# A change to a kernel

A Trainium2 kernel in raw Bass. Each change is traced through the code before it is run; then its result is given, and at the end why.

## The inputs

The reference program's inputs, by name, type and shape:

~~~text
x: float32 [16, 100, 256]
ctx_768: float32 [16, 361, 192]
mask_BxS2_bk0: bool [16, 361]
g_xattn: float32 [4]
g_ffn: float32 [4]
L0_xattn_ln_x_g: float32 [192]
L0_xattn_ln_x_b: float32 [192]
L0_xattn_ln_l_g: float32 [256]
L0_xattn_ln_l_b: float32 [256]
L0_xattn_qn_g: float32 [64]
L0_xattn_kn_g: float32 [64]
L0_xattn_Wq: float32 [256, 256]
L0_xattn_Wkv: float32 [512, 192]
L0_xattn_Wlkv: float32 [512, 256]
L0_xattn_Wo: float32 [256, 256]
L0_xattn_bo: float32 [256]
L0_ffn_router_w: float32 [256, 8]
L0_ffn_router_b: float32 [8]
L0_ffn_w1: float32 [8, 256, 2048]
L0_ffn_b1: float32 [8, 2048]
L0_ffn_w2: float32 [8, 1024, 256]
L0_ffn_b2: float32 [8, 256]
L1_xattn_Wq: float32 [256, 512]
L1_xattn_Wk: float32 [192, 512]
L1_xattn_Wv: float32 [192, 512]
L1_xattn_Wo: float32 [512, 256]
L1_xattn_bo: float32 [256]
L1_ffn_Ws1: float32 [256, 128]
L1_ffn_Ws2: float32 [128, 256]
L1_ffn_W1: float32 [8, 256, 128]
L1_ffn_W2: float32 [8, 128, 256]
L1_ffn_Wr: float32 [256, 8]
L2_xattn_Wq: float32 [256, 256]
L2_xattn_Wk: float32 [256, 192]
L2_xattn_Wv: float32 [256, 192]
L2_xattn_Wo: float32 [256, 256]
L2_xattn_bo: float32 [256]
L2_ffn_gate_w: float32 [8, 256]
L2_ffn_weight: float32 [8, 256, 256]
L3_xattn_ln1_g: float32 [256]
L3_xattn_ln1_b: float32 [256]
L3_xattn_ln2_g: float32 [192]
L3_xattn_ln2_b: float32 [192]
L3_xattn_Wq: float32 [256, 256]
L3_xattn_bq: float32 [256]
L3_xattn_Wk: float32 [192, 256]
L3_xattn_bk: float32 [256]
L3_xattn_Wv: float32 [192, 256]
L3_xattn_bv: float32 [256]
L3_xattn_Wo: float32 [256, 256]
L3_xattn_bo: float32 [256]
L3_ffn_slot_init: float32 [64, 256]
L3_ffn_w1: float32 [512, 128]
L3_ffn_b1: float32 [128]
L3_ffn_w2: float32 [128, 64]
L3_ffn_b2: float32 [64]
L3_ffn_tau: float32 [1]
L3_ffn_Wih: float32 [768, 256]
L3_ffn_Whh: float32 [768, 256]
L3_ffn_bih: float32 [768]
L3_ffn_bhh: float32 [768]
L3_ffn_wq: float32 [256, 64]
L3_ffn_bq: float32 [64]
L3_ffn_wk: float32 [256, 64]
L3_ffn_bk: float32 [64]
L3_ffn_wv: float32 [256, 256]
L3_ffn_bv: float32 [256]
L3_ffn_ln_g: float32 [256]
L3_ffn_ln_b: float32 [256]
L3_ffn_wvp: float32 [256, 256]
L3_ffn_bvp: float32 [256]
L3_ffn_wo: float32 [256, 256]
L3_ffn_bo: float32 [256]
~~~

## The kernel

This version passes the check below. Parts that the changes do not touch are left out, as marked.

~~~python
from contextlib import ExitStack
import concourse.bass as bass
from concourse import mybir
ALU = mybir.AluOpType
ACT = mybir.ActivationFunctionType
F32 = mybir.dt.float32
U8 = mybir.dt.uint8
U32 = mybir.dt.uint32
I32 = mybir.dt.int32
AXX = mybir.AxisListType.X
B, T, D = 16, 100, 256
NC, DC = 361, 192
P = 128
# ... lines 14 to 16 left out
HALF = DC // 2
CW = (HALF, HALF)
# ... lines 19 to 31 left out
STEPS = tuple(sum(len(g) for g in gs) for gs in GROUPS)
# ... lines 33 to 37 left out
E1, HID1 = 8, 128
E2 = 8
NS, TOPS, DQ = 64, 8, 64
BY_CHUNK = (4, 3, 0, 1, 2)
# ... lines 42 to 48 stand in the diff
    def __getattr__(self, name):
        return self.by_name[name]
def signals(nc, ctx, phase, names):
    return Named(**{n: ctx.enter_context(nc.semaphore(f"{phase}_{n}")) for n in names.split()})
class Signal:
    def __init__(self, sem, before):
        self.sem, self.before = sem, before
def raised_by_attention(L):
    H, own_ctx = HEADS[L], L in (0, 3)
    per_batch = {"ln_ctx": 10 * own_ctx, "rstd_ctx": own_ctx, "ln_x": 4 * NORMS[L], "rstd_x": NORMS[L],
                 "proj": STEPS[L], "copied": STEPS[L], "mask_row": L == 0, "qk_rms": 4 * 5 * (L == 0), "rqk": 5 * (L == 0),
                 "scores": H, "maxed": MAXES[L] * H, "exped": H, "probs_turned": H, "probs_copied": H, "pv": H,
# ... lines 61 to 63 left out
    counts.update(ctx_in0=16 * B, ctx_in1=16 * B, mask_in0=8 * B * (L == 0), mask_in1=8 * B * (L == 0), cleared=1)
    return counts
def two_follow(t, more):
    return more and not (isinstance(t, int) and t == B - 2)
def wait_for(eng, signal, count):
    if isinstance(count, int) and count <= 0:
        return
    eng.wait_ge(signal.sem, signal.before + count)
def apart(eng):
    eng.nop(nofuse=True)
def wait_count(eng, sem, count):
    if isinstance(count, int) and count <= 0:
        return
    eng.wait_ge(sem, count)
def pipelined(eng, prepare, attend, finish, n=B):
    prepare(0, 0)
    attend(0, 0, True)
    attend(1, 1, True)
    with eng.Fori(1, n // 2 - 1) as i:
        attend(2 * i, 0, True)
        attend(2 * i + 1, 1, True)
    attend(n - 2, 0, True)
    attend(n - 1, 1, False)
    finish(n - 1, 1)
# ... lines 88 to 93 left out
def flamingo_kernel(nc, a, out):
    ctx = ExitStack()
    with ctx:
        def sb(name, shape, dt=F32):
            return ctx.enter_context(nc.sbuf_tensor(name, shape, dt))
        def ps(name, shape):
            return ctx.enter_context(nc.psum_tensor(name, shape, F32))
        X = sb("X", [P, B, D])
        ident = sb("ident", [P, P])
        gates = sb("gates", [P, 8])
        x_st6 = sb("x_st6", [P, B, 6])
        neg_half = sb("neg_half", [P, 32])
        work = sb("work", [P, WORK])
        bank = [ps(f"bank{i}", [P, 512]) for i in range(8)]
# ... lines 108 to 124 left out
        def resident(phase, name, chunks, parts=P):
# ... lines 126 to 134 left out
        def column(phase, name, chunks=1):
# ... lines 136 to 169 left out
        ones = sb("ones", [P, P])
        zeros = sb("zeros", [P, D])
        iota = row(1, "iota")
        ew0 = resident(1, "F0_router_w", 2)
        eb0 = row(1, "F0_router_b")
        ew1 = resident(3, "F1_Wr", 2)
        up1 = resident(3, "F1_up", 2)
        down1 = resident(3, "F1_down", 1 + E1)
        ew2 = resident(5, "F2_gateT", 2)
# ... lines 179 to 181 left out
        start = signals(nc, ctx, "start", "x_loaded consts gates gates_done neg_half scaled zeros")
        loaded = [ctx.enter_context(nc.semaphore(f"weights_loaded_{p}")) for p in range(8)]
        n_loads = [0] * 8
        for p, _, _ in loads:
            n_loads[p] += 1
        ended = ctx.enter_context(nc.semaphore("phase_ended"))
        stored = ctx.enter_context(nc.semaphore("stored"))
        shared = signals(nc, ctx, "attn", " ".join(raised_by_attention(0)))
        at = []
        for L in range(4):
            before = {n: sum(raised_by_attention(k)[n] for k in range(L)) for n in raised_by_attention(0)}
            at.append(Named(**{n: Signal(sem, before[n]) for n, sem in shared.by_name.items()}))
# ... lines 194 to 202 stand in the diff
                      "attn_copied comm y_stats rstd_y y_normed y_turned y_copied values values_done mixed mixed_copied "
                      "out resid")
        area = Area()
# ... lines 206 to 226 left out
        unused_by_3 = area.at
# ... lines 228 to 234 left out
        PT_bank = (bank[2], bank[3])
        O_bank = bank[4]
# ... lines 237 to 245 stand in the diff
        IF = [area.take(2) for _ in range(2)]
        ED = [area.take(6) for _ in range(2)]
        WF = [area.take(9) for _ in range(2)]
        WB = [area.take(8) for _ in range(2)]
        mixture = area.at
        XR0 = area.take(B, D)
        OH = area.take(B, E0)
        LGA, V8A, I8A = area.take(B, E0), area.take(B, 8), area.take(B, 8, dt=U32)
# ... lines 254 to 267 left out
        TR = [area.take(D) for _ in range(2)]
        TT = [area.take(2, P) for _ in range(2)]
# ... lines 270 to 281 stand in the diff
        MEAN = area.take(2, 1)
        GH = area.take(3 * D)
        HG = [area.take(T) for _ in range(2)]
        LV = area.take(B, 8)
        pair = [Named(AL=area.take(2, NS), ALP=area.take(2, P), AS=area.take(2), AR=area.take(2),
                                ALT=area.take(T), DEN=area.take(1), SU=area.take(D), SUT=area.take(2, P),
                                at=area.at, RZ=area.take(2 * D), NN=area.take(D), S=area.take(D), ST=area.take(2, P),
# ... lines 289 to 292 left out
        LS, LR = [work[:, w.at:w.at + B * NS].rearrange("p (b n) -> p b n", b=B) for w in pair]
# ... lines 294 to 321 left out
        def end(eng):
            eng.drain().then_inc(ended, 1)
# ... lines 324 to 327 left out
        def _(sp):
# ... lines 329 to 386 left out
            def routed_experts():
# ... lines 388 to 390 left out
                def load(i, j):
# ... lines 392 to 402 left out
                    sp.dma_start(TR[j][:, :], sorted_x[bass.ds(i * P, P), :]).then_inc((s.rows_in0, s.rows_in1)[j], 16)
# ... lines 404 to 407 left out
                    sp.dma_start(B2[j][:, :], a["F0_b2"][one, :].broadcast_to([P, D])).then_inc((s.w2_in0, s.w2_in1)[j], 16)
                def store(i, j):
                    sp.wait_ge(s.y_copied, i + 1)
                    apart(sp)
                    sp.dma_start(sorted_y[bass.ds(i * P, P), :], YR[j][:, :]
# ... lines 413 to 415 left out
                with sp.Fori(1, TILES0 // 2) as i:
                    for j in range(2):
                        load(2 * i + j, j)
# ... lines 419 to 428 stand in the diff
                if p % 2 == 0:
                    attention(p // 2)
# ... lines 431 to 436 left out
            sp.dma_start(out.rearrange("b t d -> t b d"), X[0:T, :, :]).then_inc(stored, 16)
            sp.wait_ge(stored, 16)
        @block.gpsimd
        def _(pool):
            nc.gpsimd.memset(zeros[:, :], 0.0).then_inc(start.zeros, 1)
            nc.gpsimd.memset(ones[:, :], 1.0).then_inc(start.zeros, 1)
# ... lines 443 to 473 left out
            def rstd_x(s, p, last=True):
                begin(pool, p)
                pool.wait_ge(s.ln_x, B + 1)
                nc.gpsimd.tensor_tensor(Frs[0:T, :], Frs[0:T, :], neg_half[0:T, 0:B], ALU.pow).then_inc(s.rstd_x, 1)
                if last:
                    end(pool)
            def routed_experts():
                s = mx0
                rstd_x(s, 1, last=False)
                pool.wait_ge(s.places, PLACED)
                pool.wait_ge(s.zeroed, 16)
                for t in range(B):
                    nc.gpsimd.indirect_dma_start(sorted_x, bass.IndirectOffsetOnAxis(PI[0:T, t:t + 1], 0), XR0[0:T, t, :],
# ... lines 487 to 489 left out
                pool.wait_ge(s.y_stored1, 8 * TILES0)
                for t in range(B):
# ... lines 492 to 501 stand in the diff
                def one(u, k):
                    pool.wait_ge(s.y_stats, 4 * (u + 1))
# ... lines 504 to 508 left out
                end(pool)
# ... lines 510 to 515 left out
        def _(act):
            act.wait_ge(start.gates, 16)
            nc.scalar.activation(gates[:, :], gates[:, :], ACT.Tanh).then_inc(start.gates_done, 1)
# ... lines 519 to 521 left out
            def attention(L):
# ... lines 523 to 531 left out
                def step(t, j, n):
                    src = J_bank[(j * STEPS[L] + n) % 2]
                    wait_for(act, s.proj, STEPS[L] * t + n + 1)
                    if L == 3:
                        if n == 0:
                            for c in range(2):
                                ins = nc.scalar.activation(XT[j][:, c, 0:T], src[:, c * T:(c + 1) * T], ACT.Identity,
                                                           bias=x_bias[3][:, c:c + 1], scale=x_gain[3][:, c:c + 1])
                        elif n in (1, 2):
                            c, m = n - 1, CW[n - 1]
                            ins = nc.scalar.activation(CT[j][0:m, c, :], src[0:m, 0:NKP], ACT.Identity,
                                                       bias=ctx_bias[3][0:m, c:c + 1], scale=ctx_gain[3][0:m, c:c + 1])
                        elif n == 3:
                            for m in range(2):
                                ins = nc.scalar.activation(QT[j][:, m, :], src[:, m * T:(m + 1) * T], ACT.Identity,
                                                           bias=bq3s[:, m:m + 1], scale=scale)
# ... lines 548 to 590 left out
                def o_copy(t, j):
                    wait_for(act, s.o_turned, t + 1)
                    wait_for(act, s.out, t)
                    if L == 3:
                        for c in range(2):
                            m = CW[c]
                            ins = nc.scalar.activation(OT[0:m, c, :], R_bank[0:m, c * T:(c + 1) * T], ACT.Identity,
                                                       bias=ctx_bias[3][0:m, c:c + 1], scale=ctx_gain[3][0:m, c:c + 1])
# ... lines 599 to 603 left out
                def v_copy(t, j):
                    wait_for(act, s.valued, t + 1)
                    for m in range(2):
                        ins = nc.scalar.activation(OT[:, 2 + m, :], R_bank[:, m * T:(m + 1) * T], ACT.Identity,
                                                   bias=bv3[:, m:m + 1])
                    ins.then_inc(s.v_copied.sem, 1)
                def prepare(t, j):
                    for n in range(STEPS[L]):
                        step(t, j, n)
                def attend(t, j, more):
# ... lines 614 to 637 left out
                pipelined(act, prepare, attend, finish)
                end(act)
            def x_copy(s, t, j):
# ... lines 641 to 649 stand in the diff
                act.wait_ge(loaded[1], 16 * n_loads[1])
                in_turn(act, lambda t, j: x_copy(s, t, j))
                def rows_copy(i, j):
                    act.wait_ge(s.rows_turned, i + 1)
                    nc.scalar.copy(TT[j][:, :, :], bank[0][:, 0:2 * P].rearrange("p (c t) -> p c t", c=2)
                                   ).then_inc(s.rows_copied, 1)
                def tile(i, j, more):
                    for f in range(HID0 // P):
                        n = 8 * i + f
                        act.wait_ge(s.gate, n + 1)
                        wait_count(act, s.hidden, n - 1)
                        nc.scalar.activation(SG[f % 2][:, :], bank[2 + f % 2][:, 0:P], ACT.Sigmoid,
                                             bias=B1[j][:, 8 + f:9 + f]).then_inc(s.sigmoid, 1)
                    if more:
                        rows_copy(i + 1, 1 - j)
                pipelined(act, rows_copy, tile, lambda i, j: None, TILES0)
                end(act)
# ... lines 667 to 706 stand in the diff
                begin(act, 7)
                act.wait_ge(s.w_in, 16 * len(slot_loads))
                def prepare(t, j):
                    x_copy(s, t, j)
                def attend(t, j, more):
                    act.wait_ge(s.hidden, t + 1)
                    if isinstance(t, int) and t == 0:
                        act.wait_ge(s.consts, 9)
                    nc.scalar.activation(HG[j][:, :], bank[1 + j][:, 0:T], ACT.Gelu, bias=Sb1[:, 0:1]).then_inc(s.gelu, 1)
                    if more:
                        prepare(t + 1, 1 - j)
                pipelined(act, prepare, attend, lambda t, j: None)
                def weights(u, k):
# ... lines 720 to 723 left out
                    ins.then_inc(s.exped, 1)
# ... lines 725 to 772 left out
        def _(dve):
# ... lines 774 to 776 left out
            def attention(L):
# ... lines 778 to 929 left out
                def prepare(t, j):
                    norms(0, 0)
                    norms(1, 1)
                    if L == 0:
                        mask_row(0, 0)
                        mask_row(1, 1)
                        for part in rms_parts:
                            part(0, 0)
                def attend(t, j, more):
# ... lines 939 to 958 left out
                pipelined(dve, prepare, attend, residual)
                end(dve)
            def x_stats(s, L):
                wait_for(dve, at[L].x_stats, B)
                for t in range(B):
                    nc.vector.bn_aggr(Fmv[0:T, t, :], x_st6[0:T, t, :]).then_inc(s.ln_x, 1)
                dve.wait_ge(s.ln_x, B)
                nc.vector.tensor_scalar(Frs[0:T, :], Fmv[0:T, :, 1], LN_EPS, None, ALU.add).then_inc(s.ln_x, 1)
                dve.wait_ge(s.rstd_x, 1)
            def x_norm(s, t, j):
                wait_count(dve, s.x_turned, t - 1)
# ... lines 970 to 997 stand in the diff
                dve.wait_ge(loaded[1], 16 * n_loads[1])
                x_stats(s, 0)
                def prepare(t, j):
                    x_norm(s, t, j)
                    dve.wait_ge(s.ln_x, B + 1 + t + 1)
                    nc.vector.tensor_copy(XR0[0:T, bass.ds(t, 1), :].rearrange("p o d -> p (o d)"), FX[j][0:T, :]
                                          ).then_inc(s.xr_copied, 1)
                def attend(t, j, more):
                    if more:
                        prepare(t + 1, 1 - j)
                    dve.wait_ge(s.logits, t + 1)
                    nc.vector.tensor_tensor(LGA[0:T, bass.ds(t, 1), :].rearrange("p o e -> p (o e)"), bank[1][0:T, 0:E0],
                                            eb0[0:T, :], ALU.add).then_inc(s.route, 1)
# ... lines 1011 to 1015 left out
                for t in range(B):
                    nc.vector.max_index(I8A[0:T, t, :], V8A[0:T, t, :], LGA[0:T, t, :]).then_inc(s.route, 1)
# ... lines 1018 to 1068 left out
                nc.vector.tensor_tensor(PLACE[0:T, :, :], PLACE[0:T, :, :], OH[0:T, :, :], ALU.mult).then_inc(s.places, 1)
# ... lines 1070 to 1074 left out
                def tile(i, j):
                    for f in range(HID0 // P):
# ... lines 1077 to 1081 left out
                        nc.vector.scalar_tensor_tensor(AC[:, f, :], bank[4 + f % 2][:, 0:P], B1[j][:, f:f + 1],
                                                       SG[f % 2][:, :], ALU.add, ALU.mult).then_inc(s.hidden, 1)
# ... lines 1084 to 1088 left out
                nc.vector.scalar_tensor_tensor(X[0:T, :, :], XR0[0:T, :, :], gates[0:T, 4:5], X[0:T, :, :], ALU.mult, ALU.add
                                               ).then_inc(s.resid, 1)
                end(dve)
# ... lines 1092 to 1197 stand in the diff
                begin(dve, 7)
                x_stats(s, 3)
                for k in range(2):
# ... lines 1201 to 1206 left out
                nc.vector.tensor_scalar(TAU[:, 1:2], TAU[:, 0:1], -1.0, None, ALU.mult).then_inc(s.consts, 1)
                dve.wait_ge(s.consts, 3)
                nc.vector.tensor_scalar(MEAN[:, :, :], MEAN[:, :, :], 1.0 / NS, None, ALU.mult).then_inc(s.consts, 1)
# ... lines 1210 to 1213 left out
                nc.vector.reciprocal(TAU[:, 0:1], TAU[:, 1:2]).then_inc(s.consts, 1)
# ... lines 1215 to 1221 left out
                def prepare(t, j):
                    wait_count(dve, s.picked, 2 * (t - 1))
                    x_norm(s, t, j)
                def attend(t, j, more):
                    if more:
                        prepare(t + 1, 1 - j)
                    dve.wait_ge(s.ln_x, B + 1 + t + 1)
                    nc.vector.tensor_copy(XS[0:T, bass.ds(t, 1), 0:D].rearrange("p o d -> p (o d)"), FX[j][0:T, :]
                                          ).then_inc(s.picked, 1)
                    dve.wait_ge(s.logits, t + 1)
                    nc.vector.tensor_tensor(LS[0:T, bass.ds(t, 1), :].rearrange("p o n -> p (o n)"), bank[3][0:T, 0:NS],
                                            Sb2[0:T, :], ALU.add).then_inc(s.picked, 1)
# ... lines 1234 to 1331 left out
                def residual(u, k):
                    dve.wait_ge(s.out, u + 1)
                    r = pair[k].RZ[0:T, :].rearrange("p (m d) -> p m d", m=2)
                    nc.vector.tensor_tensor(r, bank[4 * k + 2][0:T, :].rearrange("p (m d) -> p m d", m=2),
                                            Sbo[0:T, :].rearrange("p (o d) -> p o d", o=1).broadcast_to([T, 2, D]), ALU.add
                                            ).then_inc(s.resid, 1)
                    dve.wait_ge(s.resid, 2 * u + 1)
                    xt = X[0:T, bass.ds(2 * u, 2), :]
                    nc.vector.scalar_tensor_tensor(xt, r, gates[0:T, 7:8], xt, ALU.mult, ALU.add).then_inc(s.resid, 1)
# ... lines 1341 to 1352 left out
        def _(pe):
# ... lines 1354 to 1375 left out
                    def x_turn():
                        wait_for(pe, s.ln_x, 4 * NORMS[L] * (t + 1))
                        src = XN2[j] if NORMS[L] == 2 else XN[j]
                        for c in range(2):
                            ins = tr(dst[:, c * T:(c + 1) * T], src[0:T, c * P:(c + 1) * P], ident[0:T, 0:T])
                        return ins
# ... lines 1382 to 1503 left out
                def prepare(t, j):
                    for n in range(STEPS[L]):
                        step(t, j, n)
# ... lines 1507 to 1541 left out
            def x_turn(s, t, j):
                pe.wait_ge(s.ln_x, B + 1 + t + 1)
                wait_count(pe, s.x_copied, t)
                for c in range(2):
                    ins = nc.tensor.transpose(bank[0][:, c * T:(c + 1) * T], FX[j][0:T, c * P:(c + 1) * P], ident[0:T, 0:T])
                ins.then_inc(s.x_turned, 1)
            def logits(s, w, n_route, t, j):
                pe.wait_ge(s.x_copied, t + 1)
                wait_count(pe, s.route, n_route * (t - 1) + 1)
                for c in range(2):
                    ins = nc.tensor.matmul(bank[1][0:T, 0:8], FXT[j][:, c, :], w[:, c, :], start=(c == 0), stop=(c == 1))
                ins.then_inc(s.logits, 1)
            def routed_experts():
# ... lines 1555 to 1557 left out
                def attend(t, j, more):
                    pe.wait_ge(s.x_copied, t + 1)
                    if more:
                        x_turn(s, t + 1, 1 - j)
                    logits(s, ew0, 1, t, j)
# ... lines 1563 to 1575 left out
                def tile(i, j, more):
# ... lines 1577 to 1589 left out
                    pe.wait_ge(s.hidden, 8 * (i + 1))
# ... lines 1591 to 1593 left out
                        ins = nc.tensor.matmul(bank[6 + j][:, 0:D], AC[:, f, :], W2[j][:, f, :],
                                               start=(f == 0), stop=(f == HID0 // P - 1))
# ... lines 1596 to 1675 stand in the diff
                begin(pe, 7)
                pe.wait_ge(s.w_in, 16 * len(slot_loads))
# ... lines 1678 to 1686 left out
                def prepare(t, j):
                    x_turn(s, t, j)
                def attend(t, j, more):
                    pe.wait_ge(s.x_copied, t + 1)
# ... lines 1691 to 1693 left out
                    ins.then_inc(s.hidden, 1)
# ... lines 1695 to 1700 left out
                def turn(src, k):
                    for c in range(2):
                        ins = tr(bank[4 * k][:, c * P:(c + 1) * P], src[:, c * P:(c + 1) * P], ident[:, :])
                    return ins
# ... lines 1705 to 1839 left out
~~~

## The check

Each version is built for the chip and then run in the instruction-level simulator with its race detector on. The run must end, and the outputs must be finite and agree with the reference within bounds. A version can fail by a data race, a semaphore race, a deadlock, NaN or inf, wrong values, a read of memory that it has not written, or a refusal by the build. The simulator fills memory that was never written with NaN and refuses most reads of bytes that still belong to an earlier tile.

## Change 1, to the kernel above

~~~diff
--- before.py
+++ after.py
@@ -42,7 +42,22 @@
 SQUARES_AT = (0, 3, 6, 11, 15)
 PHASES = 8
 PLACED = 29
-WORK = 24600
+WORK = 25200
+NTOK = B * T
+TILES = -(-NTOK // P)
+GROUP = 4 * T
+Y_BANKS = 4
+FIRST_TILES = 3
+ROUTE_EXP1 = 1 + 2 * TILES + 1
+ROUTE_EXP2 = (1 + 2 * FIRST_TILES + 1, 1 + 3 * FIRST_TILES + 2 + 9 + 2 * (TILES - FIRST_TILES) + 1)
+def tile_rows(i):
+    return min(P, NTOK - i * P)
+def pieces(i):
+    lo, hi = i * P, i * P + tile_rows(i)
+    return [(b, max(lo, b * T) - b * T, min(hi, (b + 1) * T) - b * T, max(lo, b * T) - lo)
+            for b in range(lo // T, -(-hi // T))]
+def moved_by(i):
+    return 16 * sum(len(pieces(k)) for k in range(i % 2, i + 1, 2))
 class Named:
     def __init__(self, **by_name):
         self.by_name = by_name
@@ -194,9 +209,9 @@
         mx0 = signals(nc, ctx, "routed", "ln_x rstd_x x_turned x_copied logits route "
                       "xr_copied ranks places zeroed scattered rows_in0 rows_in1 w1_in0 w1_in1 w2_in0 w2_in1 rows_turned rows_copied value gate sigmoid hidden out "
                       "y_copied y_stored0 y_stored1 gathered resid")
-        mx1 = signals(nc, ctx, "squared", "ln_x rstd_x x_turned x_copied logits route exped ones hidden relu squared masked "
-                      "h_turned h_copied out resid")
-        mx2 = signals(nc, ctx, "linear", "ln_x rstd_x x_turned x_copied logits route exped out combined resid")
+        mx1 = signals(nc, ctx, "squared", "ln_x rstd_x x_turned x_copied logits route exped hidden relu squared out combined "
+                      "moved0 moved1 resid")
+        mx2 = signals(nc, ctx, "linear", "ln_x rstd_x x_turned x_copied logits route exped out combined moved0 moved1 resid")
         mx3 = signals(nc, ctx, "slots", "w_in consts const_sums ln_x rstd_x x_turned x_copied hidden gelu logits picked "
                       "exped alpha sums alpha_turned alpha_copied pooled pooled_turned pooled_copied gru_in rz_in rz_tanh "
                       "rz_done n_tanh slots_new s_turned s_copied qkv qk_copied v_done attn masked attn_exped attn_turned "
@@ -237,9 +252,10 @@
         R_bank = bank[5]
         J_bank = (bank[6], bank[7])
         area = Area()
+        Fmv, Frs = area.take(B, 2), area.take(B)
+        normed = area.at
         FX = [area.take(D) for _ in range(2)]
         FXT = [area.take(2, T) for _ in range(2)]
-        Fmv, Frs = area.take(B, 2), area.take(B)
         LG = [area.take(8) for _ in range(2)]
         V8 = [area.take(8) for _ in range(2)]
         I8 = [area.take(8, dt=U32) for _ in range(2)]
@@ -270,12 +286,15 @@
         SG = [area.take(P) for _ in range(2)]
         AC = area.take(HID0 // P, P)
         YR = [area.take(D) for _ in range(2)]
-        area.at = mixture
-        RL = [area.take(3 * HID1) for _ in range(3)]
-        SQ = [area.take(3 * HID1) for _ in range(3)]
-        HT = [area.take(3, T) for _ in range(3)]
-        area.at = mixture
-        ACC = area.take(D)
+        area.at = normed
+        GX = [area.take(D) for _ in range(4)]
+        GXT = area.take(2, NTOK)
+        GLG, GV8, GI8 = area.take(TILES, 8), area.take(TILES, 8), area.take(TILES, 8, dt=U32)
+        GIF, GED, GW, GWB = area.take(TILES, 2), area.take(5, TILES), area.take(TILES, 8), area.take(TILES, 8)
+        ACC = [area.take(D) for _ in range(2)]
+        YB = area.take(B, D)
+        RL = [area.take(GROUP) for _ in range(2)]
+        HS = area.take(1 + E1, NTOK)
         area.at = mixture
         XS = area.take(B, D + 1)
         ML = area.take(B, NS)
@@ -419,10 +438,18 @@
                         store(2 * i + j - 2, j)
                 store(TILES0 - 2, 0)
                 store(TILES0 - 1, 1)
+            def move_rows(s, chunks):
+                for i in range(TILES):
+                    sp.wait_ge(s.combined, chunks * (i + 1))
+                    for b, lo, hi, at_row in pieces(i):
+                        sp.dma_start(YB[lo:hi, b, :], ACC[i % 2][at_row:at_row + hi - lo, :]
+                                     ).then_inc((s.moved0, s.moved1)[i % 2], 16)
             def squared_experts():
                 begin(sp, 3)
+                move_rows(mx1, 1 + E1)
             def linear_experts():
                 begin(sp, 5)
+                move_rows(mx2, E2)
             def slot_mixer():
                 begin(sp, 7)
             for p in range(PHASES):
@@ -492,10 +519,18 @@
                     nc.gpsimd.indirect_dma_start(XR0[0:T, t, :], None, sorted_y,
                                                  bass.IndirectOffsetOnAxis(PI[0:T, t:t + 1], 0)).then_inc(s.gathered, 16)
                 end(pool)
+            def add_rows(s):
+                for b in range(B):
+                    for i in range(b * T // P, ((b + 1) * T - 1) // P + 1):
+                        pool.wait_ge((s.moved0, s.moved1)[i % 2], moved_by(i))
+                    nc.gpsimd.tensor_tensor(X[0:T, b, :], X[0:T, b, :], YB[0:T, b, :], ALU.add).then_inc(s.resid, 1)
+                end(pool)
             def squared_experts():
-                rstd_x(mx1, 3)
+                rstd_x(mx1, 3, last=False)
+                add_rows(mx1)
             def linear_experts():
-                rstd_x(mx2, 5)
+                rstd_x(mx2, 5, last=False)
+                add_rows(mx2)
             def slot_mixer():
                 s = mx3
                 rstd_x(s, 7, last=False)
@@ -641,9 +676,13 @@
                 act.wait_ge(s.x_turned, t + 1)
                 nc.scalar.copy(FXT[j][:, :, :], bank[0][:, 0:2 * T].rearrange("p (c t) -> p c t", c=2)
                                ).then_inc(s.x_copied, 1)
-            def exp_difference(s, n_route, t, j):
-                act.wait_ge(s.route, n_route * t + 4)
-                nc.scalar.activation(ED[j][0:T, 1:2], ED[j][0:T, 0:1], ACT.Exp).then_inc(s.exped, 1)
+            def pair_copy(s, u):
+                act.wait_ge(s.x_turned, u + 1)
+                nc.scalar.copy(GXT[:, :, 2 * T * u:2 * T * (u + 1)].rearrange("p c (m t) -> p m c t", m=2),
+                               bank[u % 2][:, 0:4 * T].rearrange("p (m c t) -> p m c t", m=2, c=2)).then_inc(s.x_copied, 1)
+            def exp_difference(s, n, lo, hi):
+                act.wait_ge(s.route, n)
+                nc.scalar.activation(GED[:, 1, lo:hi], GED[:, 0, lo:hi], ACT.Exp).then_inc(s.exped, 1)
             def routed_experts():
                 s = mx0
                 begin(act, 1)
@@ -667,40 +706,34 @@
             def squared_experts():
                 s = mx1
                 begin(act, 3)
-                def hidden(t, j, g):
-                    act.wait_ge(s.hidden, 3 * t + g + 1)
-                    nc.scalar.activation(RL[g][0:T, :], bank[2 + g][0:T, 0:3 * HID1], ACT.Relu).then_inc(s.relu, 1)
-                    act.wait_ge(s.relu, 3 * t + g + 1)
-                    nc.scalar.square(SQ[g][0:T, :], RL[g][0:T, :]).then_inc(s.squared, 1)
-                def prepare(t, j):
-                    x_copy(s, 0, 0)
-                    x_copy(s, 1, 1)
-                    exp_difference(s, 9, 0, 0)
-                    for g in range(3):
-                        hidden(0, 0, g)
-                def attend(t, j, more):
-                    if more:
-                        exp_difference(s, 9, t + 1, 1 - j)
-                    for g in range(3):
-                        if g == 2 and two_follow(t, more):
-                            x_copy(s, t + 2, j)
-                        if more:
-                            hidden(t + 1, 1 - j, g)
-                pipelined(act, prepare, attend, lambda t, j: None)
+                def hidden(g, c):
+                    n = (1 + E1) * g + c
+                    act.wait_ge(s.hidden, n + 1)
+                    wait_count(act, s.squared, n - 1)
+                    nc.scalar.activation(RL[n % 2][:, :], bank[n % 3][:, 0:GROUP], ACT.Relu).then_inc(s.relu, 1)
+                def squares(g, c):
+                    n = (1 + E1) * g + c
+                    act.wait_ge(s.relu, n + 1)
+                    nc.scalar.square(HS[:, c, g * GROUP:(g + 1) * GROUP], RL[n % 2][:, :]).then_inc(s.squared, 1)
+                for u in range(B // 2):
+                    pair_copy(s, u)
+                for g in range(B // 4):
+                    for c in range(1 + E1):
+                        hidden(g, c)
+                        if g + c > 0:
+                            squares(*divmod((1 + E1) * g + c - 1, 1 + E1))
+                        if g == 0 and c == 3:
+                            exp_difference(s, ROUTE_EXP1, 0, TILES)
+                squares(B // 4 - 1, E1)
                 end(act)
             def linear_experts():
                 s = mx2
                 begin(act, 5)
-                def prepare(t, j):
-                    x_copy(s, 0, 0)
-                    x_copy(s, 1, 1)
-                    exp_difference(s, 11, 0, 0)
-                def attend(t, j, more):
-                    if more:
-                        exp_difference(s, 11, t + 1, 1 - j)
-                    if two_follow(t, more):
-                        x_copy(s, t + 2, j)
-                pipelined(act, prepare, attend, lambda t, j: None)
+                for u in range(B // 2):
+                    pair_copy(s, u)
+                    if u == 1:
+                        exp_difference(s, ROUTE_EXP2[0], 0, FIRST_TILES)
+                exp_difference(s, ROUTE_EXP2[1], FIRST_TILES, TILES)
                 end(act)
             def slot_mixer():
                 s = mx3
@@ -970,28 +1003,41 @@
                 nc.vector.tensor_scalar(FX[j][0:T, :], X[0:T, bass.ds(t, 1), :].rearrange("p o d -> p (o d)"),
                                         Fmv[0:T, bass.ds(t, 1), 0:1].rearrange("p o n -> p (o n)"),
                                         Frs[0:T, bass.ds(t, 1)], ALU.subtract, ALU.mult).then_inc(s.ln_x, 1)
-            def choose(s, n, t, j, bias=None):
-                b = n * t
-                dve.wait_ge(s.logits, t + 1)
-                if bias is None:
-                    nc.vector.tensor_copy(LG[j][0:T, :], bank[1][0:T, 0:8]).then_inc(s.route, 1)
-                else:
-                    nc.vector.tensor_tensor(LG[j][0:T, :], bank[1][0:T, 0:8], bias[0:T, :], ALU.add).then_inc(s.route, 1)
-                dve.wait_ge(s.route, b + 1)
-                apart(dve)
-                nc.vector.max(V8[j][0:T, :], LG[j][0:T, :]).then_inc(s.route, 1)
-                dve.wait_ge(s.route, b + 2)
-                apart(dve)
-                nc.vector.max_index(I8[j][0:T, :], V8[j][0:T, :], LG[j][0:T, :]).then_inc(s.route, 1)
-                nc.vector.tensor_tensor(ED[j][0:T, 0:1], V8[j][0:T, 1:2], V8[j][0:T, 0:1], ALU.subtract).then_inc(s.route, 1)
-                dve.wait_ge(s.route, b + 3)
-                nc.vector.tensor_copy(IF[j][0:T, :], I8[j][0:T, 0:2]).then_inc(s.route, 1)
-            def first_weight(s, n, t, j):
-                dve.wait_ge(s.exped, t + 1)
-                nc.vector.tensor_scalar(ED[j][0:T, 2:3], ED[j][0:T, 1:2], 1.0, None, ALU.add).then_inc(s.route, 1)
-                dve.wait_ge(s.route, n * t + 6)
-                nc.vector.reciprocal(ED[j][0:T, 3:4], ED[j][0:T, 2:3]).then_inc(s.route, 1)
-                dve.wait_ge(s.route, n * t + 7)
+            def pair_norm(s, t):
+                wait_count(dve, s.x_turned, t // 2 - 1)
+                nc.vector.tensor_scalar(GX[t % 4][0:T, :], X[0:T, t, :], Fmv[0:T, t, 0:1], Frs[0:T, t:t + 1],
+                                        ALU.subtract, ALU.mult).then_inc(s.ln_x, 1)
+            def choose(s, n, lo, hi):
+                m = hi - lo
+                dve.wait_ge(s.logits, hi)
+                for i in range(lo, hi):
+                    k = tile_rows(i)
+                    nc.vector.tensor_copy(GLG[0:k, i, :], bank[7][0:k, 8 * i:8 * i + 8]).then_inc(s.route, 1)
+                dve.wait_ge(s.route, n + m)
+                for i in range(lo, hi):
+                    nc.vector.max(GV8[:, i, :], GLG[:, i, :]).then_inc(s.route, 1)
+                dve.wait_ge(s.route, n + 2 * m)
+                nc.vector.tensor_tensor(GED[:, 0, lo:hi], GV8[:, lo:hi, 1], GV8[:, lo:hi, 0], ALU.subtract).then_inc(s.route, 1)
+                for i in range(lo, hi):
+                    nc.vector.max_index(GI8[:, i, :], GV8[:, i, :], GLG[:, i, :]).then_inc(s.route, 1)
+                dve.wait_ge(s.route, n + 3 * m + 1)
+                nc.vector.tensor_copy(GIF[:, lo:hi, :], GI8[:, lo:hi, 0:2]).then_inc(s.route, 1)
+                return n + 3 * m + 2
+            def first_weight(s, n, k, lo, hi):
+                dve.wait_ge(s.exped, k)
+                nc.vector.tensor_scalar(GED[:, 2, lo:hi], GED[:, 1, lo:hi], 1.0, None, ALU.add).then_inc(s.route, 1)
+                dve.wait_ge(s.route, n + 1)
+                nc.vector.reciprocal(GED[:, 3, lo:hi], GED[:, 2, lo:hi]).then_inc(s.route, 1)
+                dve.wait_ge(s.route, n + 2)
+                return n + 2
+            def one_hot(out, which, lo, hi):
+                m = hi - lo
+                return nc.vector.tensor_tensor(out[:, lo:hi, :], iota[:, :].rearrange("p (o e) -> p o e", o=1).broadcast_to([P, m, 8]),
+                                               GIF[:, lo:hi, which:which + 1].broadcast_to([P, m, 8]), ALU.is_equal)
+            def weighted(out, w, lo, hi):
+                m = hi - lo
+                return nc.vector.tensor_tensor(out[:, lo:hi, :], out[:, lo:hi, :],
+                                               w.rearrange("p (m o) -> p m o", o=1).broadcast_to([P, m, 8]), ALU.mult)
             def routed_experts():
                 s = mx0
                 begin(dve, 1)
@@ -1092,106 +1138,84 @@
             def squared_experts():
                 s = mx1
                 begin(dve, 3)
-                for j in range(2):
-                    nc.vector.memset(WF[j][0:T, 0:1], 1.0).then_inc(s.ones, 1)
+                nc.vector.memset(GLG[:, TILES - 1, :], 0.0).then_inc(s.route, 1)
                 dve.wait_ge(loaded[3], 16 * n_loads[3])
                 dve.wait_ge(loaded[1], 16 * n_loads[1])
-                dve.wait_ge(s.ones, 2)
+                dve.wait_ge(s.route, 1)
                 x_stats(s, 1)
-                def route(t, j):
-                    first_weight(s, 9, t, j)
-                    nc.vector.tensor_scalar(ED[j][0:T, 4:5], ED[j][0:T, 3:4], 1.0, None, ALU.is_ge).then_inc(s.route, 1)
-                    dve.wait_ge(s.route, 9 * t + 8)
-                    nc.vector.tensor_scalar(WF[j][0:T, 1:9], iota[0:T, :], IF[j][0:T, 0:1], ED[j][0:T, 4:5],
-                                            ALU.is_equal, ALU.mult).then_inc(s.route, 1)
-                    dve.wait_ge(s.route, 9 * t + 9)
-                def mask(t, j, g):
-                    dve.wait_ge(s.squared, 3 * t + g + 1)
-                    v = SQ[g][0:T, :].rearrange("p (e n) -> p e n", e=3)
-                    w = WF[j][0:T, 3 * g:3 * g + 3].rearrange("p (e o) -> p e o", o=1).broadcast_to([T, 3, HID1])
-                    nc.vector.tensor_tensor(v, v, w, ALU.mult).then_inc(s.masked, 1)
-                def h_copy(t, j, g):
-                    dve.wait_ge(s.h_turned, 3 * t + g + 1)
-                    nc.vector.tensor_copy(HT[g][:, :, :], bank[5 + (3 * j + g) % 2][:, 0:3 * T].rearrange("p (c t) -> p c t", c=3)
-                                          ).then_inc(s.h_copied, 1)
-                def residual(t, j):
-                    dve.wait_ge(s.out, t + 1)
-                    xt = X[0:T, bass.ds(t, 1), :].rearrange("p o d -> p (o d)")
-                    nc.vector.scalar_tensor_tensor(xt, bank[7][0:T, 0:D], gates[0:T, 5:6], xt, ALU.mult, ALU.add
-                                                   ).then_inc(s.resid, 1)
-                def prepare(t, j):
-                    x_norm(s, 0, 0)
-                    x_norm(s, 1, 1)
-                    choose(s, 9, t, j)
-                    route(t, j)
-                    for g in range(3):
-                        mask(t, j, g)
-                def attend(t, j, more):
-                    h_copy(t, j, 0)
-                    if more:
-                        choose(s, 9, t + 1, 1 - j)
-                    h_copy(t, j, 1)
-                    if more:
-                        route(t + 1, 1 - j)
-                    h_copy(t, j, 2)
-                    if more:
-                        mask(t + 1, 1 - j, 0)
-                    residual(t, j)
-                    if two_follow(t, more):
-                        x_norm(s, t + 2, j)
-                    if more:
-                        mask(t + 1, 1 - j, 1)
-                        mask(t + 1, 1 - j, 2)
-                pipelined(dve, prepare, attend, lambda t, j: None)
+                for t in range(B):
+                    pair_norm(s, t)
+                n = choose(s, 1, 0, TILES)
+                assert n == ROUTE_EXP1 + TILES + 1
+                n = first_weight(s, n, 1, 0, TILES)
+                nc.vector.tensor_scalar(GED[:, 4, :], GED[:, 3, :], 1.0, None, ALU.is_ge).then_inc(s.route, 1)
+                one_hot(GW, 0, 0, TILES).then_inc(s.route, 1)
+                dve.wait_ge(s.route, n + 2)
+                nc.vector.tensor_scalar(GED[:, 4, :], GED[:, 4, :], gates[:, 5:6], None, ALU.mult).then_inc(s.route, 1)
+                dve.wait_ge(s.route, n + 3)
+                weighted(GW, GED[:, 4, :], 0, TILES).then_inc(s.route, 1)
+                dve.wait_ge(s.route, n + 4)
+                for i in range(TILES):
+                    k, acc = tile_rows(i), ACC[i % 2]
+                    for c in range(1 + E1):
+                        q, done = 5 * i + c // 2, (1 + E1) * i + c
+                        y = bank[3 + q % Y_BANKS][0:k, (c % 2) * D:(c % 2 + 1) * D]
+                        dve.wait_ge(s.out, (1 + E1) * i + min(c // 2 * 2 + 2, 1 + E1))
+                        if c == 0:
+                            if i >= 2:
+                                dve.wait_ge((s.moved0, s.moved1)[i % 2], moved_by(i - 2))
+                            nc.vector.tensor_scalar(acc[0:k, :], y, gates[0:k, 5:6], None, ALU.mult).then_inc(s.combined, 1)
+                        else:
+                            dve.wait_ge(s.combined, done)
+                            nc.vector.scalar_tensor_tensor(acc[0:k, :], y, GW[0:k, i, c - 1:c], acc[0:k, :], ALU.mult, ALU.add
+                                                           ).then_inc(s.combined, 1)
                 end(dve)
             def linear_experts():
                 s = mx2
                 begin(dve, 5)
+                nc.vector.memset(GLG[:, TILES - 1, :], 0.0).then_inc(s.route, 1)
                 dve.wait_ge(loaded[5], 16 * n_loads[5])
                 dve.wait_ge(loaded[1], 16 * n_loads[1])
+                dve.wait_ge(s.route, 1)
                 x_stats(s, 2)
-                def route(t, j):
-                    first_weight(s, 11, t, j)
-                    nc.vector.tensor_tensor(ED[j][0:T, 4:5], ED[j][0:T, 1:2], ED[j][0:T, 3:4], ALU.mult).then_inc(s.route, 1)
-                    nc.vector.tensor_scalar(WF[j][0:T, 0:8], iota[0:T, :], IF[j][0:T, 0:1], ED[j][0:T, 3:4],
-                                            ALU.is_equal, ALU.mult).then_inc(s.route, 1)
-                    dve.wait_ge(s.route, 11 * t + 8)
-                    nc.vector.tensor_scalar(WB[j][0:T, :], iota[0:T, :], IF[j][0:T, 1:2], ED[j][0:T, 4:5],
-                                            ALU.is_equal, ALU.mult).then_inc(s.route, 1)
-                    dve.wait_ge(s.route, 11 * t + 10)
-                    nc.vector.tensor_tensor(WF[j][0:T, 0:8], WF[j][0:T, 0:8], WB[j][0:T, :], ALU.add).then_inc(s.route, 1)
-                    dve.wait_ge(s.route, 11 * t + 11)
-                def combine(t, j, g):
-                    dve.wait_ge(s.out, 4 * t + g + 1)
-                    for k in range(2):
-                        e = 2 * g + k
-                        y, w = bank[2 + g][0:T, k * D:(k + 1) * D], WF[j][0:T, e:e + 1]
+                for t in range(8):
+                    pair_norm(s, t)
+                def route(n, k, lo, hi):
+                    n = choose(s, n, lo, hi)
+                    assert n == ROUTE_EXP2[k - 1] + hi - lo + 1
+                    dve.wait_ge(s.route, n)
+                    one_hot(GW, 0, lo, hi).then_inc(s.route, 1)
+                    one_hot(GWB, 1, lo, hi).then_inc(s.route, 1)
+                    n = first_weight(s, n + 2, k, lo, hi)
+                    nc.vector.tensor_scalar(GED[:, 3, lo:hi], GED[:, 3, lo:hi], gates[:, 6:7], None, ALU.mult).then_inc(s.route, 1)
+                    dve.wait_ge(s.route, n + 1)
+                    nc.vector.tensor_tensor(GED[:, 4, lo:hi], GED[:, 1, lo:hi], GED[:, 3, lo:hi], ALU.mult).then_inc(s.route, 1)
+                    weighted(GW, GED[:, 3, lo:hi], lo, hi).then_inc(s.route, 1)
+                    dve.wait_ge(s.route, n + 2)
+                    weighted(GWB, GED[:, 4, lo:hi], lo, hi).then_inc(s.route, 1)
+                    dve.wait_ge(s.route, n + 4)
+                    nc.vector.tensor_tensor(GW[:, lo:hi, :], GW[:, lo:hi, :], GWB[:, lo:hi, :], ALU.add).then_inc(s.route, 1)
+                    dve.wait_ge(s.route, n + 5)
+                    return n + 5
+                n = route(1, 1, 0, FIRST_TILES)
+                for t in range(8, B):
+                    pair_norm(s, t)
+                for i in range(TILES):
+                    k, acc = tile_rows(i), ACC[i % 2]
+                    if i == 1:
+                        n = route(n, 2, FIRST_TILES, TILES)
+                    for e in range(E2):
+                        q, done = 4 * i + e // 2, E2 * i + e
+                        y = bank[3 + q % Y_BANKS][0:k, (e % 2) * D:(e % 2 + 1) * D]
+                        dve.wait_ge(s.out, q + 1)
                         if e == 0:
-                            wait_count(dve, s.resid, t)
-                            nc.vector.tensor_scalar(ACC[0:T, :], y, w, None, ALU.mult).then_inc(s.combined, 1)
+                            if i >= 2:
+                                dve.wait_ge((s.moved0, s.moved1)[i % 2], moved_by(i - 2))
+                            nc.vector.tensor_scalar(acc[0:k, :], y, GW[0:k, i, 0:1], None, ALU.mult).then_inc(s.combined, 1)
                         else:
-                            dve.wait_ge(s.combined, 8 * t + e)
-                            nc.vector.scalar_tensor_tensor(ACC[0:T, :], y, w, ACC[0:T, :], ALU.mult, ALU.add
+                            dve.wait_ge(s.combined, done)
+                            nc.vector.scalar_tensor_tensor(acc[0:k, :], y, GW[0:k, i, e:e + 1], acc[0:k, :], ALU.mult, ALU.add
                                                            ).then_inc(s.combined, 1)
-                def prepare(t, j):
-                    x_norm(s, 0, 0)
-                    x_norm(s, 1, 1)
-                    choose(s, 11, t, j)
-                    route(t, j)
-                def attend(t, j, more):
-                    if more:
-                        choose(s, 11, t + 1, 1 - j)
-                    if two_follow(t, more):
-                        x_norm(s, t + 2, j)
-                    for g in range(4):
-                        combine(t, j, g)
-                        if g == 1 and more:
-                            route(t + 1, 1 - j)
-                    dve.wait_ge(s.combined, 8 * (t + 1))
-                    xt = X[0:T, bass.ds(t, 1), :].rearrange("p o d -> p (o d)")
-                    nc.vector.scalar_tensor_tensor(xt, ACC[0:T, :], gates[0:T, 6:7], xt, ALU.mult, ALU.add
-                                                   ).then_inc(s.resid, 1)
-                pipelined(dve, prepare, attend, lambda t, j: None)
                 end(dve)
             def slot_mixer():
                 s = mx3
@@ -1596,80 +1620,92 @@
                     ins.then_inc(s.out, 1)
                 pipelined(pe, rows_turn, tile, lambda i, j: None, TILES0)
                 end(pe)
+            def pair_turn(s, u):
+                wait_count(pe, s.x_copied, u - 1)
+                for m in range(2):
+                    pe.wait_ge(s.ln_x, B + 1 + 2 * u + m + 1)
+                    for c in range(2):
+                        ins = nc.tensor.transpose(bank[u % 2][:, (2 * m + c) * T:(2 * m + c + 1) * T],
+                                                  GX[(2 * u + m) % 4][0:T, c * P:(c + 1) * P], ident[0:T, 0:T])
+                ins.then_inc(s.x_turned, 1)
+            def turned(i):
+                return -(-(i * P + tile_rows(i)) // (2 * T))
+            def tile_logits(s, w, i):
+                pe.wait_ge(s.x_copied, turned(i))
+                k = tile_rows(i)
+                for c in range(2):
+                    ins = nc.tensor.matmul(bank[7][0:k, 8 * i:8 * i + 8], GXT[:, c, i * P:i * P + k], w[:, c, :],
+                                           start=(c == 0), stop=(c == 1))
+                ins.then_inc(s.logits, 1)
             def squared_experts():
                 s = mx1
                 begin(pe, 3)
                 pe.wait_ge(loaded[3], 16 * n_loads[3])
-                def hidden(t, j, g):
-                    wait_count(pe, s.relu, 3 * (t - 1) + g + 1)
-                    for c in range(2):
-                        ins = nc.tensor.matmul(bank[2 + g][0:T, 0:3 * HID1], FXT[j][:, c, :],
-                                               up1[:, c, 3 * HID1 * g:3 * HID1 * (g + 1)], start=(c == 0), stop=(c == 1))
+                def hidden(g, c):
+                    n = (1 + E1) * g + c
+                    if n == 0:
+                        pe.wait_ge(s.x_copied, B // 2)
+                    if n >= 3:
+                        pe.wait_ge(s.relu, n - 2)
+                    for k in range(2):
+                        ins = nc.tensor.matmul(bank[n % 3][:, 0:GROUP], up1[:, k, c * HID1:(c + 1) * HID1],
+                                               GXT[:, k, g * GROUP:(g + 1) * GROUP], start=(k == 0), stop=(k == 1))
                     ins.then_inc(s.hidden, 1)
-                def turn(t, j, g):
-                    pe.wait_ge(s.masked, 3 * t + g + 1)
-                    wait_count(pe, s.h_copied, 3 * t + g - 1)
-                    for k in range(3):
-                        ins = nc.tensor.transpose(bank[5 + (3 * j + g) % 2][:, k * T:(k + 1) * T],
-                                                  SQ[g][0:T, k * HID1:(k + 1) * HID1], ident[0:T, 0:T])
-                    ins.then_inc(s.h_turned, 1)
-                def down(t, j, g):
-                    pe.wait_ge(s.h_copied, 3 * t + g + 1)
-                    if g == 0:
-                        wait_count(pe, s.resid, t)
-                    for k in range(3):
-                        ins = nc.tensor.matmul(bank[7][0:T, 0:D], HT[g][:, k, :], down1[:, 3 * g + k, :],
-                                               start=(g == 0 and k == 0), stop=(g == 2 and k == 2))
-                    if g == 2:
-                        ins.then_inc(s.out, 1)
-                def prepare(t, j):
-                    x_turn(s, 0, 0)
-                    x_turn(s, 1, 1)
-                    logits(s, ew1, 9, t, j)
-                    for g in range(3):
-                        hidden(t, j, g)
-                def attend(t, j, more):
-                    turn(t, j, 0)
-                    if more:
-                        logits(s, ew1, 9, t + 1, 1 - j)
-                    turn(t, j, 1)
-                    down(t, j, 0)
-                    down(t, j, 1)
-                    turn(t, j, 2)
-                    if more:
-                        hidden(t + 1, 1 - j, 0)
-                    down(t, j, 2)
-                    if more:
-                        hidden(t + 1, 1 - j, 1)
-                    if two_follow(t, more):
-                        x_turn(s, t + 2, j)
-                    if more:
-                        hidden(t + 1, 1 - j, 2)
-                pipelined(pe, prepare, attend, lambda t, j: None)
+                def down(i):
+                    k = tile_rows(i)
+                    for c in range(1 + E1):
+                        q = 5 * i + c // 2
+                        if c == 0:
+                            last = (i * P + k - 1) // GROUP
+                            pe.wait_ge(s.squared, (1 + E1) * (last + 1))
+                        if c % 2 == 0 and q >= Y_BANKS:
+                            before = q - Y_BANKS
+                            pe.wait_ge(s.combined, (1 + E1) * (before // 5) + min(2 * (before % 5) + 2, 1 + E1))
+                        nc.tensor.matmul(bank[3 + q % Y_BANKS][0:k, (c % 2) * D:(c % 2 + 1) * D], HS[:, c, i * P:i * P + k],
+                                         down1[:, c, :], start=True, stop=True).then_inc(s.out, 1)
+                for u in range(B // 2):
+                    pair_turn(s, u)
+                for i in range(TILES):
+                    tile_logits(s, ew1, i)
+                tiles = 0
+                for g in range(B // 4):
+                    for c in range(1 + E1):
+                        hidden(g, c)
+                        if g > 0 and c % 3 == 2:
+                            down(tiles)
+                            tiles += 1
+                for i in range(tiles, TILES):
+                    down(i)
                 end(pe)
             def linear_experts():
                 s = mx2
                 begin(pe, 5)
                 pe.wait_ge(loaded[5], 16 * n_loads[5])
-                def experts(t, j, g):
-                    wait_count(pe, s.combined, 8 * (t - 1) + 2 * g + 2)
+                def experts(i, g):
+                    q, k = 4 * i + g, tile_rows(i)
+                    if q >= Y_BANKS:
+                        pe.wait_ge(s.combined, 2 * (q - Y_BANKS) + 2)
                     for c in range(2):
-                        ins = nc.tensor.matmul(bank[2 + g][0:T, :], FXT[j][:, c, :],
+                        ins = nc.tensor.matmul(bank[3 + q % Y_BANKS][0:k, :], GXT[:, c, i * P:i * P + k],
                                                lin2[:, c, 2 * g:2 * g + 2, :].rearrange("p e n -> p (e n)"),
                                                start=(c == 0), stop=(c == 1))
                     ins.then_inc(s.out, 1)
-                def prepare(t, j):
-                    x_turn(s, 0, 0)
-                    x_turn(s, 1, 1)
-                    logits(s, ew2, 11, t, j)
-                def attend(t, j, more):
-                    if more:
-                        logits(s, ew2, 11, t + 1, 1 - j)
+                for u in range(2):
+                    pair_turn(s, u)
+                for i in range(FIRST_TILES):
+                    tile_logits(s, ew2, i)
+                for u in range(2, 4):
+                    pair_turn(s, u)
+                for g in range(4):
+                    experts(0, g)
+                for u in range(4, B // 2):
+                    pair_turn(s, u)
+                pe.wait_ge(s.route, 1 + FIRST_TILES)
+                for i in range(FIRST_TILES, TILES):
+                    tile_logits(s, ew2, i)
+                for i in range(1, TILES):
                     for g in range(4):
-                        experts(t, j, g)
-                    if two_follow(t, more):
-                        x_turn(s, t + 2, j)
-                pipelined(pe, prepare, attend, lambda t, j: None)
+                        experts(i, g)
                 end(pe)
             def slot_mixer():
                 s = mx3
~~~

### Trace

1. Hunks in order.
- Constants: WORK becomes 25200; NTOK=1600, TILES=13, GROUP=400; row-piece helpers and two route targets appear.
- Semaphores: mx1 and mx2 lists change and gain moved0/moved1.
- Area: Fmv/Frs move ahead of FX; GX, GXT, GLG, GV8, GI8, GIF, GED, GW, GWB, ACC[2], YB, RL, HS overlay from `normed`.
- SP: `move_rows` copies ACC to YB.
- Pool: `add_rows` adds YB into X, then ends the phase.
- ACT: `pair_copy`, batched exp, relu and square per group.
- DVE: `pair_norm`, batched `choose`, weights, and combine from banks 3..6.
- PE: `pair_turn` in banks 0/1, logits in bank 7, hidden in banks 0..2, outputs in banks 3..6.

2. Does the overlay fit? Fmv and Frs take 48, GX reaches 1072, GXT 4272, three 104s reach 4584, GIF/GED/GW/GWB (26+65+104+104) reach 4883, ACC 5395, YB 9491, RL 10291, HS 9*1600 reaches 24691. This is over the old 24600 and under 25200. `work` grows by 2400 bytes per partition; the SBUF total cannot be formed, because declarations are left out. The mx1 list goes from 16 names to 15 and mx2 from 10 to 12, one semaphore more.

3. Turn pipeline. DVE writes GX[t%4] after x_turned >= t//2-1; for t=4 that is 1, so pair 0, the last reader of GX[0], is turned. For t=15 it is 6, so pair 5 is turned. PE waits ln_x >= 17+2u+m+1, matching 16 aggregates, one add and the norms. Bank u%2 is rewritten after x_copied >= u-1, meaning pair u-2 is copied. Four 100-column transposes fill 400 of 512 columns. The copy reads (m c t) and writes `p m c t` of GXT, so token order is kept.

4. Logits. `turned(i)` gives 1, 2, 2, 3 and finally 8; tile 2 ends at row 384, under the 400 rows of two pairs. All tiles share bank 7, each with start on c=0. Could a later start spoil an earlier tile? The Trainium skill's PSUM page says first_mm clears bits and not data, and each group is finished before the next begins. In phase 3 DVE waits for logits 13. In phase 5 it reads after 3, and PE waits `1 + FIRST_TILES` = 4, the memset plus three copies, before touching bank 7 again. No bank conflict follows.

5. Rows 64..127 of tile 12: `memset(GLG[:, TILES - 1, :], 0.0)` writes them, with route >= 1 waited before the 64-row copy. Every other GLG row is copied at full height. GV8, GI8 and GED then cover 128 written partitions; exp of 0 is 1. The gates tanh is over all 128 partitions. The iota builder `row` is left out, so its height rests on that line.

6. Route counts, phase 3: memset 1, copies 14, max 27, subtract 28 (ROUTE_EXP1 = 28), indices 41 (wait 1+39+1), GIF copy 42, equal to the assertion. `first_weight` gives 43 and 44; is_ge 45, one-hot 46, gate multiply 47, weighted 48, each consumer waiting for its producer. GIF at 42 is covered by the wait on 43.

7. Route counts, phase 5: 1, 4, 7, 8 (ROUTE_EXP2[0] = 8), 11, 12 (assert 12), one-hots 14, weights 16, gate 17, product 18, GW 19, GWB 20, sum 21. Second call: 31, 41, 42 (ROUTE_EXP2[1] = 1+9+2+9+20+1 = 42), 52, 53 (assert 42+11). The GWB multiply waits 18, where the product is done; the sum waits n+4 = 20.

8. Hidden and squares. Bank n%3 is rewritten after relu >= n-2, so unit n-3 was read. Hidden 0 waits x_copied 8, clearing banks 0/1. RL[n%2] waits squared >= n-1; ACT has issued squares up to n-2 by then, so nothing blocks itself. The last square, unit 35, follows the loop.

9. Down. Tile 3 covers rows 384..511, last group 1, and waits squared 18; PE is then at hidden unit 20, and ACT reaches square 17 after hidden 18. Tile 8 ends at row 1151, group 2, wait 27. Tiles 9..12 wait 36, issued after all hidden units. Output q=4 waits combined 2, q=5 waits 4, q=8 waits min(10,9)=9: each bank's previous pair has been read. DVE waits out for both halves, 2 at c=0 and 9 at c=8, so it never reads a bank while its other half is being written.

10. Phase 5 outputs: q>=4 waits 2(q-4)+2, and DVE waits out q+1. Is there a cycle? DVE route 1 needs logits 3, which need only pairs 0 and 1; ACT then does exp 1. Norms 8..15 feed pairs 4..7. PE sends all logits before its first combined wait, and route 2 needs logits 13 and exp 2, which ACT reaches after its eight copies. No cycle.

11. Row moves. pieces(0) is (0,0,100,0),(1,0,28,100); pieces(1) is (1,28,100,0),(2,0,56,72). The Trainium skill's DMA page warns that in-flight DMAs sharing a semaphore can meet a wait early. Tile 2's copies need combined for tile 2, whose first write waits moved0 >= 32, both pieces of tile 0 complete. Thus every threshold is unambiguous, and ACC reuse is closed by the same wait. Batch 15 waits tiles 11 and 12, so pool ends only after all moves.

12. X: could pool's add meet a DVE read? Norms of all 16 batches precede every combine after tile 0, but tile 0 too: in phase 5 `for t in range(8, B)` precedes the tile loop. The chain norms, combined, SP wait, moved, pool orders it. GpSimd operands are all SBUF. The count that `begin` waits is left out; pool called `end` once before and still does.

13. Values: squared sum is gate*(shared + w*expert), linear in the down product as before. Linear weights carry the gate in GED row 3 and thereby in row 4. Both agree with the removed formulas.

14. The riskiest new access is pool's in-place write of X beside DVE norms and moving DMAs; the `moved` waits with DVE's gating close it. Residual risk sits in the space total and the unprinted `row` and `begin`. The forecast is a pass.

Verdict before the run: it passes the check (chance of passing: 82 in 100).

### Result

The version passed the check. It also gave the right result on a Trainium2 chip.

## Why change 1 passed

A near version failed with a data race:

~~~text
RaceCondition: Single-core race (core 0)
READ(work) without proper synchronization with prior op WRITE(work) which is DVE instruction #2196, but this READ is only synchronized with DVE instructions through #2195.
Prior Instruction I-5765 : DVE TensorCopy wait:S[linear_route]>=11 out=[dt.float32@work_set+4584:[[25200, 128], [1, 6]]] in=[dt.uint32@work_set+4480:[[25200, 128], [8, 3], [1, 2]]]  update:S[linear_route]++1
Current Instruction I-5766 : DVE TensorTensor out=[dt.float32@work_set+4675:[[25200, 128], [1, 24]]] in=[dt.float32@iota_set:[[8, 128], [0, 3], [1, 8]], dt.float32@work_set+4584:[[25200, 128], [2, 3], [0, 8]]] op=AluOpType.is_equal  update:S[linear_route]++1
~~~

From that version to this one:

~~~diff
--- before.py
+++ after.py
@@ -1184,4 +1184,5 @@
                     n = choose(s, n, lo, hi)
                     assert n == ROUTE_EXP2[k - 1] + hi - lo + 1
+                    dve.wait_ge(s.route, n)
                     one_hot(GW, 0, lo, hi).then_inc(s.route, 1)
                     one_hot(GWB, 1, lo, hi).then_inc(s.route, 1)
~~~

The easiest place to break is DVE reading back its own result in `linear_experts`. The last instruction of `choose` copies `GI8` into `GIF` and raises `s.route` to n. The next instruction, `one_hot(GW, 0, lo, hi)`, reads `GIF`. In the printed code `dve.wait_ge(s.route, n)` stands between them, with n = 12 in the first call and 53 in the second.

The near version lacks only that line. Its message names the pair. I-5765 is a TensorCopy that waits for `linear_route` >= 11 and writes at offset 4584. I-5766 is an `is_equal` TensorTensor that reads offset 4584 with no wait of its own. The widths (3 tiles, 24 outputs) fit the first call. The wait on 11 covers the indices and not the copy, so the read is ordered only through the DVE instruction before it. The same line covers `one_hot(GWB, 1, lo, hi)`.

The rule comes from the message and the Trainium skill's VectorE page: the DRAIN after an op does not make a same-engine read-after-write safe, and a semaphore does.

`squared_experts` needs no such line. Its `one_hot` follows `first_weight`, which waits for 43 and 44, and the `GIF` copy was increment 42. The near version was not run on a chip as far as is shown.

The trace in hindsight. The forecast was right. The deciding place is in steps 6 and 7, and they close it only in part. Step 6 names the `GIF` cover for phase 3 ("covered by the wait on 43"). Step 7 counts "assert 12, one-hots 14" correctly but never quotes `dve.wait_ge(s.route, n)` between them, the one line that orders the phase 5 read. Its counts 12, 21, 42 and 53 hold on recount.

Step 5 left the height of `iota` to an unprinted builder; the message prints `iota_set:[[8, 128]`, so it has 128 partitions. The space total of step 2 and the `begin` of step 12 rested on left-out lines; the build and the passing run settle them for this version. The offsets of step 2 agree with the message's 4480, 4584 and 4675.

To carry over. When per-tile DVE work is batched and a helper ends on an unwaited write, check at each call that a wait reaches the helper's last increment before the first instruction that reads that result, even on the same engine.
